# A change to a kernel

A Trainium2 kernel in raw Bass. Each change is traced through the code before it is run; then its result is given, and at the end why.

## The inputs

From the reference program:

~~~python
kernel_name = 'mk_macaron_d1_jaxref_r8_82bf64'
_drawn_inputs = setup_inputs
def setup_inputs(seed: int=0):
    np.random.seed(seed)
    _w = jnp.asarray
    def _L0_attn_setup():
        import jax, jax.numpy as jnp
        import numpy as np
        GAMMA = 0.96875
        H = 128
        B = 4
        L = 256
        key = jax.random.key(seed)
        k0, k1, k2, k3, k4 = jax.random.split(key, 5)
        x = jax.random.normal(k0, (B, L, H), dtype=jnp.float32)
        weight_q = jax.random.normal(k1, (H, H), dtype=jnp.float32) / H
        weight_k = jax.random.normal(k2, (H, H), dtype=jnp.float32) / H
        weight_v = jax.random.normal(k3, (H, H), dtype=jnp.float32) / H
        theta = jax.random.normal(k4, (H,), dtype=jnp.float32) / H
        return {'x': x, 'weight_q': weight_q, 'weight_k': weight_k, 'weight_v': weight_v, 'theta': theta}
    _L0_attn_in = _L0_attn_setup()
    def _L0_ffn_setup():
        import jax, jax.numpy as jnp
        import numpy as np
        B, S, D, H, E, F, K = (2, 128, 128, 16, 8, 512, 2)
        EPS = 1e-05
        def _layernorm(x, g, b):
            mu = jnp.mean(x, axis=-1, keepdims=True)
            var = jnp.mean(jnp.square(x - mu), axis=-1, keepdims=True)
            return (x - mu) * jax.lax.rsqrt(var + EPS) * g + b
        key = jax.random.key(seed)
        ks = jax.random.split(key, 12)
        w = lambda k, shape: jax.random.normal(k, shape, dtype=jnp.float32) * 0.02
        return {'x': jax.random.normal(ks[0], (B, S, D), dtype=jnp.float32), 'ln1_g': jnp.ones((D,), jnp.float32), 'ln1_b': jnp.zeros((D,), jnp.float32), 'ln2_g': jnp.ones((D,), jnp.float32), 'ln2_b': jnp.zeros((D,), jnp.float32), 'Wq': w(ks[1], (D, D)), 'Wk': w(ks[2], (D, D)), 'Wv': w(ks[3], (D, D)), 'Wo': w(ks[4], (D, D)), 'Wg': w(ks[5], (D, E)), 'W1': w(ks[6], (E, D, F)), 'b1': jnp.zeros((E, F), jnp.float32), 'W2': w(ks[7], (E, F, D)), 'b2': jnp.zeros((E, D), jnp.float32)}
    _L0_ffn_in = _L0_ffn_setup()
    _d = {'L0_attn_x': _L0_attn_in['x'], 'L0_attn_weight_q': _L0_attn_in['weight_q'], 'L0_attn_weight_k': _L0_attn_in['weight_k'], 'L0_attn_weight_v': _L0_attn_in['weight_v'], 'L0_attn_theta': _L0_attn_in['theta'], 'L0_ffn_ln1_g': _L0_ffn_in['ln1_g'], 'L0_ffn_ln1_b': _L0_ffn_in['ln1_b'], 'L0_ffn_ln2_g': _L0_ffn_in['ln2_g'], 'L0_ffn_ln2_b': _L0_ffn_in['ln2_b'], 'L0_ffn_Wq': _L0_ffn_in['Wq'], 'L0_ffn_Wk': _L0_ffn_in['Wk'], 'L0_ffn_Wv': _L0_ffn_in['Wv'], 'L0_ffn_Wo': _L0_ffn_in['Wo'], 'L0_ffn_Wg': _L0_ffn_in['Wg'], 'L0_ffn_W1': _L0_ffn_in['W1'], 'L0_ffn_b1': _L0_ffn_in['b1'], 'L0_ffn_W2': _L0_ffn_in['W2'], 'L0_ffn_b2': _L0_ffn_in['b2']}
    _x0 = _d['L0_attn_x']
    _d['L0_attn_x'] = jax.random.normal(jax.random.fold_in(jax.random.key(seed), 1), (4, 1024, 128), dtype=_x0.dtype)
    del _x0
    return _d
def setup_inputs(seed=0):
    import zlib
    import numpy as np
    out = dict(_drawn_inputs(seed))
    spreads = {'L0_ffn_ln1_g': (1.0, 0.6),
     'L0_ffn_ln1_b': (0.0, 0.8),
     'L0_ffn_ln2_g': (1.0, 0.6),
     'L0_ffn_ln2_b': (0.0, 0.737),
     'L0_ffn_b1': (0.0, 0.799),
     'L0_ffn_b2': (0.0, 0.444)}
    factors = {'L0_ffn_Wq': 8.0, 'L0_ffn_Wk': 8.0, 'L0_ffn_Wv': 8.0, 'L0_ffn_Wo': 8.0, 'L0_ffn_W1': 3.011}
    for name, (base, spread) in spreads.items():
        noise = np.random.default_rng([zlib.crc32(name.encode()), seed]).standard_normal(out[name].shape)
        drawn = base * np.exp(spread * noise) if base else spread * noise
        out[name] = jnp.asarray(drawn.astype(out[name].dtype))
    for name, factor in factors.items():
        out[name] = (out[name] * factor).astype(out[name].dtype)
    return out
~~~

## The kernel

This version passes the check below. Parts that the changes do not touch are left out, as marked.

~~~python
from contextlib import ExitStack
import concourse.bass as bass
from concourse import mybir
ALU = mybir.AluOpType
ACT = mybir.ActivationFunctionType
F32 = mybir.dt.float32
I32 = mybir.dt.int32
BF16 = mybir.dt.bfloat16
AX = mybir.AxisListType
P = 128
D = 128
BATCH, SEQ = 4, 1024
TOK = BATCH * SEQ
TILES = TOK // P
CHUNKS = TILES // 4
HEADS, DH = 16, 8
GH = 4
GROUPS = BATCH * HEADS // GH
PAIRS = GH // 2
KT = SEQ // P
ROWS = 64
EXPERTS, FF = 8, 512
FB = FF // P
BLOCKS = EXPERTS * FB
# ... lines 25 to 30 stand in the diff
AT_PLACE, AT_WEIGHT = D, D + 1
CLEARS = 52
# ... lines 33 to 39 stand in the diff
Q_PARTS = (0, 0, 1, 1, 0, 2)
K_PARTS = (0, 1, 0, 1, 2, 0)
MAX_ROW = 8 * len(Q_PARTS)
SCORE_ROWS = MAX_ROW + 3
C_IDENT, C_MASK, C_ROW, C_COL, C_RANK = 0, 128, 256, 384, 385
# ... lines 45 to 51 stand in the diff
C_SPARE = C_DEST + 2 * KT
C_END = C_SPARE + 2 * MOE_TILES
# ... lines 54 to 61 left out
def asides(g):
    jobs = {}
# ... lines 64 to 67 left out
        jobs[3] = ("nm", g, 1)
    if g + 1 < GROUPS:
        jobs[12] = ("nm", g + 1, 0)
    b, gi = mixed_batch(g), g % 4
    if b is not None and gi < 2:
        c = 2 * b + gi
# ... lines 74 to 84 stand in the diff
        order += [(layer, "turn", 0), (layer, "turn", 1)]
        order += [(layer, what, c) for c in range(2) for what in ("k", "q", "v")]
        for g in range(-1, GROUPS):
            jobs = asides(g)
            for s in range(16):
                if g >= 0:
                    order += [(layer, "s", g, s, 0), (layer, "s", g, s, 1)]
                if s in jobs:
# ... lines 93 to 99 stand in the diff
    for layer in range(2):
# ... lines 101 to 108 left out
        order.append((layer, "ctx", GROUPS - 1, 1))
# ... lines 110 to 116 stand in the diff
def m_bank(i):
    return 2 + 2 * (i % 2)
class Chain:
    def __init__(self, eng, sem, apart=None):
        self.eng, self.sem, self.n, self.base, self.apart = eng, sem, 0, 0, apart
    def link(self, ins):
        self.mark(ins)
        self.need()
    def mark(self, ins):
        self.n += 1
        ins.then_inc(self.sem, 1)
    def need(self):
        self.eng.wait_ge(self.sem, self.base + self.n)
        if self.apart and not isinstance(self.base, int):
            self.apart()
# ... lines 132 to 138 left out
def macaron(nc, x_in, small_in, w, out):
    with ExitStack() as ctx:
        def sb(name, shape, dt=F32):
            return ctx.enter_context(nc.sbuf_tensor(name, shape, dt))
        def sem(name):
            return ctx.enter_context(nc.semaphore(name))
        x = sb("x", [P, TILES * D])
        qkv = sb("qkv", [P, 3 * TILES * D])
        cx = qkv[:, 0:TILES * D]
# ... lines 148 to 150 left out
        wqkv_sb, wo_sb, wg_sb, rw_sb, tab = (part[n] for n in ("wqkv", "wo", "wg", "rw", "table"))
        cols = part["cols"]
        ident_b = sb("ident_b", [P, P], BF16)
        st = sb("st", [P, TILES * 6])
        mean = sb("mean", [P, TILES])
        var = sb("var", [P, TILES])
        rstd = sb("rstd", [P, TILES])
        rstd2 = sb("rstd2", [P, TILES])
        shift = sb("shift", [P, TILES])
# ... lines 160 to 166 stand in the diff
        mv2 = sb("mv2", [P, 4, 2])
        rs2 = sb("rs2", [P, 4])
        var2 = sb("var2", [P, 4])
        inverse_root = sb("inverse_root", [P, 4])
        gate = sb("gate", [P, 10, KT, EXPERTS])
        gs = sb("gs", [P, 10, KT])
        pos = sb("pos", [P, KT, EXPERTS])
        before = sb("before", [P, KT, EXPERTS])
        carry = sb("carry", [P, EXPERTS])
        counts = sb("counts", [P, EXPERTS])
        place = sb("place", [P, KT, 2])
        idx = sb("idx", [P, TILES, 2], I32)
        listed = sb("listed", [1, 2, MOE_TILES], I32)
        ones = sb("ones", [P, P])
        wt = [sb(f"wt{i}", [P, W_ROW]) for i in range(NWT)]
        xt = [sb(f"xt{i}", [P, 2, WIDE]) for i in range(NWT)]
# ... lines 183 to 200 left out
        with ExitStack() as phase:
            def at_(name, shape, dt=F32):
                return phase.enter_context(nc.sbuf_tensor(name, shape, dt))
# ... lines 204 to 207 left out
        with ExitStack() as phase:
            def at_(name, shape, dt=F32):
                return phase.enter_context(nc.sbuf_tensor(name, shape, dt))[:, :]
# ... lines 211 to 218 left out
        raw = [qkv[:, 9216 + 512 * i:9728 + 512 * i] for i in range(2)]
# ... lines 220 to 226 stand in the diff
        nm_dram = nc.dram_tensor("nm_scratch", [2, 48, P], BF16, kind="Internal").ap()
        ps = ctx.enter_context(nc.psum_tensor("ps", [P, 8, 512], F32))
        ident = tab[:, C_IDENT:C_IDENT + P]
        x_loaded = [sem(f"x_loaded{i}") for i in range(X_LOADS)]
# ... lines 231 to 237 left out
        s_filled, s_taken = sem("s_filled"), sem("s_taken")
        max_filled, max_taken = sem("max_filled"), sem("max_taken")
# ... lines 240 to 242 left out
        stack_loaded = [sem(f"stack_loaded{i}") for i in range(3)]
        neg_ready, nm_ready, nm_written = sem("neg_ready"), sem("nm_ready"), sem("nm_written")
        nm_stacked = [sem(f"nm_stacked{i}") for i in range(2)]
        x2_ready, x_halved, ln_ready, zn2_ready = (sem("x2_ready"), sem("x_halved"), sem("ln_ready"),
# ... lines 247 to 252 stand in the diff
        xt_loaded = [sem(f"xt_loaded{i}") for i in range(NWT)]
        mx_turned, mx_ready, h_filled, gelu_done, y_filled, my_ready, y_ready = (
            sem("mx_turned"), sem("mx_ready"), sem("h_filled"), sem("gelu_done"), sem("y_filled"),
            sem("my_ready"), sem("y_ready"))
# ... lines 257 to 274 left out
        def _(sp):
# ... lines 276 to 327 left out
            def clear_rows(pieces):
                if pieces[0] == 0:
                    sp.wait_ge(stacks_clear, 1)
                for i in pieces:
                    sp.dma_start(rows_dram.rearrange("(p a) d -> p (a d)", p=P)[:, i * CLEAR:(i + 1) * CLEAR],
# ... lines 333 to 351 stand in the diff
                    for k in range(2):
# ... lines 353 to 373 left out
        def _(pool):
# ... lines 375 to 416 left out
            def split_chunk(layer, c):
                for a, name in ((0, "k"), (1, "q")):
                    pool.wait_ge(s_taken, S_SLOT[layer, name, c] + 1)
# ... lines 420 to 426 stand in the diff
                                              rstd[:, t:t + 1], ALU.subtract, ALU.mult)
# ... lines 428 to 434 stand in the diff
            def norm2(layer, c):
                n, b = layer * CHUNKS + c, c // 2
                pool.wait_ge(ln_ready, n + 1)
                chain.link(pool.tensor_scalar(var2[:, :], mv2[:, :, 1], EPS, None, ALU.add))
                chain.link(pool.tensor_tensor(rs2[:, :], var2[:, :], inverse_root[:, :], ALU.pow))
                if layer * BATCH + b >= 2:
                    pool.wait_ge(scattered[b % 2], 16 * 2 * KT * ((layer * BATCH + b) // 2))
                for j in range(4):
                    last = pool.tensor_scalar(zn2[:, b % 2, 0, c % 2 * 4 + j, 0:D], x2[:, j * D:(j + 1) * D],
                                              mv2[:, j, 0:1], rs2[:, j:j + 1], ALU.subtract, ALU.mult)
                last.then_inc(zn2_ready, 1)
                pool.wait_ge(zn2_ready, n + 1)
                some = slice(c % 2 * 4, c % 2 * 4 + 4)
                pool.tensor_copy(zn2[:, b % 2, 1, some, 0:D], zn2[:, b % 2, 0, some, 0:D])
                pool.tensor_scalar(zn2[:, b % 2, :, some, AT_PLACE],
                                   tab[:, C_DEST:C_DEST + 2 * KT].rearrange("p (k t) -> p k t", k=2)[:, :, some],
                                   float(2 * layer * TOK + b), None, ALU.add).then_inc(row_ready, 1)
            def add_before(layer, b):
# ... lines 453 to 458 stand in the diff
                                                  ALU.add))
                pool.tensor_tensor(carry[:, :], before[:, KT - 1, :], gate[:, 8, KT - 1, :],
                                   ALU.add).then_inc(before_ready, 1)
            def scatter(layer, b, tiles):
                pool.wait_ge(placed, layer * BATCH + b + 1)
                pool.wait_ge(row_ready, 2 * (layer * BATCH + b + 1))
                if layer == 0:
                    pool.wait_ge(rows_clear, 16 * CLEARS)
                for t in tiles:
                    for k in range(2):
# ... lines 469 to 476 stand in the diff
                        pool.indirect_dma_start(
                            y_dram, bass.IndirectOffsetOnAxis(ap=goes[n % NY][:, h:h + 1], axis=0),
                            ysb[n % NY][:, h, :], None).then_inc(y_sent[n % NY], 16)
            def attend(layer):
# ... lines 481 to 483 left out
                for g in range(-1, GROUPS):
# ... lines 485 to 501 left out
                    if b is not None and gi == 3:
# ... lines 503 to 513 stand in the diff
                    pool.tensor_tensor(rqd[u].rearrange("p (b t) -> p b t", b=BATCH),
                                       rq[u].rearrange("p (b t) -> p b t", b=BATCH),
                                       tab[:, C_ROW:C_ROW + P].unsqueeze(1).broadcast_to([P, BATCH, P]),
                                       ALU.mult).then_inc(rqd_ready, 1)
# ... lines 518 to 532 left out
        def _(act):
# ... lines 534 to 602 left out
            def attend(layer):
                for g in range(-1, GROUPS):
                    G, jobs = layer * GROUPS + g, asides(g)
                    for s in range(16):
# ... lines 607 to 612 left out
                        for u in range(GH):
# ... lines 614 to 621 left out
                                act.wait_ge(pv_done, step - 2)
# ... lines 623 to 637 stand in the diff
                        act.wait_ge(y_filled, n - 1)
# ... lines 639 to 647 stand in the diff
                std(3)
# ... lines 649 to 689 left out
        def _(dve):
# ... lines 691 to 729 left out
            def context(layer, g, half):
                i = M_SLOT[layer, "ctx", g, half]
                dve.wait_ge(max_filled, i + 1)
                src = ps[:, m_bank(i), :].rearrange("p (t h n) -> p t h n", t=4, h=GH)
                rd = rden[:, half, :].rearrange("p (t h) -> p t h", t=4)
                chain.link(dve.reciprocal(rd, src[:, :, :, DH]))
                tile = (g // 4) * KT + 4 * half
                dst = cx[:, tile * D:(tile + 4) * D].rearrange("p (t n) -> p t n", t=4)
                dve.tensor_tensor(dst[:, :, g % 4 * 32:g % 4 * 32 + 32].rearrange("p t (h n) -> p t h n", h=GH),
                                  src[:, :, :, 0:DH], rd.unsqueeze(3).broadcast_to([P, 4, GH, DH]),
                                  ALU.mult).then_inc(max_taken, 1)
# ... lines 741 to 755 left out
            def attend(layer):
                for g in range(-1, GROUPS):
                    for s in range(16):
# ... lines 759 to 766 left out
                        if s == 4 and g >= 1:
                            context(layer, g - 1, 1)
# ... lines 769 to 781 stand in the diff
                    return
# ... lines 783 to 793 left out
                if gi == 3 and s < 5:
# ... lines 795 to 806 stand in the diff
            def ln2_mean(layer, c):
                chain.need()
                if layer or c:
                    dve.wait_ge(zn2_ready, layer * CHUNKS + c)
                for j in range(4):
                    last = dve.bn_aggr(mv2[:, j, :], st2[:, j, :])
                last.then_inc(ln_ready, 1)
# ... lines 814 to 820 stand in the diff
                    dve.tensor_tensor(gate[:, 1], gate[:, 0], wide(0), ALU.subtract).then_inc(lm_ready, 1)
# ... lines 822 to 874 left out
                elif k in (19, 20):
                    chain.need()
# ... lines 877 to 883 stand in the diff
                    link = dve.tensor_tensor(gate[:, 7], gate[:, 4 if k == 22 else 6], gate[:, 9], ALU.mult)
# ... lines 885 to 887 left out
                else:
                    chain.need()
                    dve.tensor_copy(idx[:, b * KT:(b + 1) * KT, :], place[:, :, :]).then_inc(placed, 1)
# ... lines 891 to 927 stand in the diff
                    n = first + i
# ... lines 929 to 941 stand in the diff
                        dve.wait_ge(y_sent[n % NY], 32 * (n // NY))
# ... lines 943 to 947 left out
                    for h in range(2):
# ... lines 949 to 960 stand in the diff
                        dve.wait_ge(y_loaded[c // 2], 32 * (layer + 1))
                    xs = x[:, :].rearrange("p (b c d) -> p b c d", b=BATCH, c=KT)[:, :, c, :]
# ... lines 963 to 1035 left out
        def _(pe):
            mm = pe.matmul
            def turn4(bank, src):
                for j in range(4):
                    last = pe.transpose(ps[:, bank, j * P:(j + 1) * P], src[:, j * P:(j + 1) * P], ident)
                return last
# ... lines 1042 to 1051 left out
            def aside(layer, job):
# ... lines 1053 to 1097 left out
                elif what == "pre":
                    pe.wait_ge(before_ready, layer * BATCH + job[1] + 1)
                    bank = s_slot(layer, *job)
                    to = ps[:, bank, 0:KT * EXPERTS]
                    mm(to, tab[:, C_EARLIER:C_EARLIER + P], gate[:, 8].rearrange("p t e -> p (t e)"), start=True,
                       stop=False)
# ... lines 1104 to 1109 stand in the diff
                    g, half = job[1:]
# ... lines 1111 to 1120 left out
            def score(layer, g, s, u):
                G = layer * GROUPS + g
# ... lines 1123 to 1165 left out
            def attend(layer):
# ... lines 1167 to 1186 left out
                            turn_context(layer, g, 0)
# ... lines 1188 to 1214 stand in the diff
                def down(i):
                    n = first + i
                    pe.wait_ge(gelu_done, FB * (n + 1))
                    if n >= 2:
# ... lines 1219 to 1238 stand in the diff
                    pe.wait_ge(rz_ready, c + 1)
# ... lines 1240 to 1293 left out
def constants():
# ... lines 1295 to 1302 left out
    t[:, C_RANK:C_RANK + EXPERTS] = EXPERTS - np.arange(EXPERTS)
# ... lines 1304 to 1309 stand in the diff
    t[:, C_SPARE:C_SPARE + 2 * MOE_TILES] = (1 + 4 * TOK + SLOTS * np.arange(MOE_TILES)[None, :, None]
# ... lines 1311 to 1342 left out
~~~

## The check

Each version is built for the chip and then run in the instruction-level simulator with its race detector on. The run must end, and the outputs must be finite and agree with the reference within bounds. A version can fail by a data race, a semaphore race, a deadlock, NaN or inf, wrong values, a read of memory that it has not written, or a refusal by the build. The simulator fills memory that was never written with NaN and refuses most reads of bytes that still belong to an earlier tile.

## Change 1, to the kernel above

~~~diff
--- before.py
+++ after.py
@@ -25,6 +25,8 @@
 X_LOADS = 4
 SLOTS = 256
 MOE_TILES = (2 * TOK + EXPERTS * (SLOTS - 1)) // SLOTS
+EARLY = -(-(2 * (TOK - SEQ) - EXPERTS * (SLOTS - 1)) // SLOTS)
+REST = MOE_TILES - EARLY
 REGION = TOK
 ROOM = EXPERTS * REGION + MOE_TILES * SLOTS
 WIDE = D + 2
@@ -33,7 +35,7 @@
 CLEAR = ROOM * WIDE // P // CLEARS
 W_B1, W_B2, W_ROW = 2 * FF, 2 * FF + FB, 2 * FF + FB + D
 NWT = 5
-NY = 4
+NY = 8
 EPS = 1e-5
 SCALE = float(DH) ** -0.5
 GAMMA = 0.96875
@@ -45,7 +47,8 @@
 C_EARLIER = C_RANK + EXPERTS
 C_BASE = C_EARLIER + P
 C_STEPS = C_BASE + EXPERTS
-C_UPTO = C_STEPS + REGION // SLOTS
+C_FULL = C_STEPS + REGION // SLOTS
+C_UPTO = C_FULL + REGION // SLOTS
 C_TILE = C_UPTO + EXPERTS * EXPERTS
 C_FIRST = C_TILE + MOE_TILES
 C_DEST = C_FIRST + MOE_TILES
@@ -74,11 +77,18 @@
         jobs.update({0: ("cx", c), 2: ("wo", c), 13: ("zt", c), 15: ("lg", c)})
     if b is not None and gi == 2:
         jobs[13] = ("pre", b)
+    if g == GROUPS - 1:
+        jobs[1] = ("cnt",)
+        jobs[14] = ("cx", CHUNKS - 2)
     return jobs
 def mixed_batch(g):
     return g // 4 - 1 if g >= 4 else None
-TAIL = (("cx", CHUNKS - 2), ("cx", CHUNKS - 1), ("wo", CHUNKS - 2), ("wo", CHUNKS - 1), ("zt", CHUNKS - 2),
-        ("zt", CHUNKS - 1), ("lg", CHUNKS - 2), ("lg", CHUNKS - 1), ("pre", BATCH - 1), ("cnt",))
+LAST = CHUNKS - 1
+LATE = (("wo", LAST - 1), ("cx", LAST), ("wo", LAST), ("zt", LAST - 1), ("lg", LAST - 1), ("zt", LAST),
+        ("lg", LAST), ("pre", BATCH - 1), ("cnt",))
+LATE_AT = {0: LATE[2:3], 1: LATE[3:4], 2: LATE[4:5], 3: LATE[5:6], 4: LATE[6:7], 7: LATE[7:9]}
+def late(layer, job):
+    return layer * len(LATE) + LATE.index(job)
 def score_slots():
     order = []
     for layer in range(2):
@@ -93,7 +103,6 @@
                     order.append((layer,) + jobs[s])
                 if g >= 0:
                     order += [(layer, "s", g, s, 2), (layer, "s", g, s, 3)]
-        order += [(layer,) + job for job in TAIL]
     return {key: i for i, key in enumerate(order)}
 def max_slots():
     order = []
@@ -110,7 +119,7 @@
     return {key: i for i, key in enumerate(order)}
 S_SLOT = score_slots()
 M_SLOT = max_slots()
-S_LAST = [S_SLOT[layer, "cnt"] + 1 for layer in range(2)]
+S_LAST = [S_SLOT[layer, "s", GROUPS - 1, 15, 3] + 1 for layer in range(2)]
 M_LAST = [M_SLOT[layer, "ctx", GROUPS - 1, 1] + 1 for layer in range(2)]
 def s_bank(i):
     return RING[i % len(RING)]
@@ -160,7 +169,7 @@
         sd = sb("sd", [P, TILES])
         ta = sb("ta", [P, TILES])
         tb = sb("tb", [P, TILES])
-        wo_out, x2 = (sb(n, [P, 512])[:, :] for n in ("wo_out", "x2"))
+        wo_out, x2, x2b = (sb(n, [P, 512])[:, :] for n in ("wo_out", "x2", "x2b"))
         cxt, mtf = ([sb(f"{n}{i}", [P, 512])[:, :] for i in range(2)] for n in ("cxt", "mtf"))
         zn2 = sb("zn2", [P, 2, 2, KT, WIDE])
         st2 = sb("st2", [P, 4, 6])
@@ -220,7 +229,7 @@
         left = qkv[:, 10240:10752]
         az = [qkv[:, 10752 + 512 * i:11264 + 512 * i] for i in range(2)]
         y_sb = qkv[:, 0:2 * TILES * D].rearrange("p (k c n) -> p k c n", k=2, c=KT)
-        plan = qkv[0:1, 6144:6144 + 8 * MOE_TILES * EXPERTS].rearrange("o (a n) -> o a n", a=8)
+        plan = qkv[0:1, 6144:6144 + 9 * MOE_TILES * EXPERTS].rearrange("o (a n) -> o a n", a=9)
         rows_dram = nc.dram_tensor("rows_scratch", [ROOM, WIDE], F32, kind="Internal").ap()
         y_dram = nc.dram_tensor("y_scratch", [1 + 2 * 2 * TOK + MOE_TILES * SLOTS, D], F32, kind="Internal").ap()
         part_dram = nc.dram_tensor("part_scratch", [2, BATCH, 2, 3, P, SEQ], BF16, kind="Internal").ap()
@@ -247,6 +256,8 @@
                                                    sem("zn2_ready"))
         lm_ready, ex_ready, chosen, before_ready, placed = (sem("lm_ready"), sem("ex_ready"), sem("chosen"),
                                                             sem("before_ready"), sem("placed"))
+        late_filled, root_ready, copied = sem("late_filled"), sem("root_ready"), sem("copied")
+        late_taken = [sem(f"late_taken{i}") for i in range(2)]
         scattered = [sem(f"scattered{i}") for i in range(2)]
         list_ready, rows_clear, row_ready = sem("list_ready"), sem("rows_clear"), sem("row_ready")
         wt_loaded = [sem(f"wt_loaded{i}") for i in range(NWT)]
@@ -333,19 +344,23 @@
                                  wt[0][:, 0:CLEAR]).then_inc(rows_clear, 16)
             def mix(layer):
                 first = layer * MOE_TILES
-                sp.wait_ge(list_ready, layer + 1)
+                sp.wait_ge(list_ready, 2 * layer + 1)
                 def row_of(i):
                     return sp.value_load(listed[0:1, 1, i:i + 1], min_val=0, max_val=ROOM - SLOTS)
                 def load(i):
                     n = first + i
                     if n >= NWT:
                         sp.wait_ge(y_ready, n - NWT + 1)
+                    if i == EARLY:
+                        sp.wait_ge(list_ready, 2 * layer + 2)
                     e = sp.value_load(listed[0:1, 0, i:i + 1], min_val=0, max_val=EXPERTS - 1)
                     sp.dma_start(wt[n % NWT][:, :], w[bass.ds(e, 1), :, :].rearrange("o p n -> (o p) n")
                                  ).then_inc(wt_loaded[n % NWT], 16)
                     if i == 0:
-                        for half in range(2):
-                            sp.wait_ge(scattered[half], 16 * 2 * KT * (layer * BATCH // 2 + BATCH // 2))
+                        sp.wait_ge(scattered[0], 16 * 2 * KT * (2 * layer + 2))
+                        sp.wait_ge(scattered[1], 16 * 2 * KT * (2 * layer + 1))
+                    if i == EARLY:
+                        sp.wait_ge(scattered[1], 16 * 2 * KT * (2 * layer + 2))
                     sp.dma_start(xt[n % NWT][:, :, :], rows_dram[bass.ds(row_of(i), SLOTS), :].rearrange(
                         "(p h) d -> p h d", h=2)).then_inc(xt_loaded[n % NWT], 16)
                 def load_sums(o):
@@ -420,7 +435,6 @@
                     pool.wait_ge(part_written, 32 * (layer * CHUNKS + c // 2 * 2))
                     parts(pool, chain, left, a, c % 2).then_inc(split_done[a], 1)
             def residual(layer, c):
-                n = layer * CHUNKS + c
                 for j in range(4):
                     t = 4 * c + j
                     last = pool.tensor_scalar(x2[:, j * D:(j + 1) * D], x[:, t * D:(t + 1) * D], mean[:, t:t + 1],
@@ -428,7 +442,7 @@
                 chain.link(last)
                 pool.wait_ge(s_taken, S_SLOT[layer, "wo", c] + 1)
                 pool.tensor_tensor(x2, x2, wo_out, ALU.add).then_inc(x2_ready, 1)
-                pool.wait_ge(x2_ready, n + 1)
+                pool.wait_ge(x2_ready, layer * (CHUNKS - 2) + c + 1)
                 chain.link(pool.tensor_scalar(wo_out, x2, 0.5, None, ALU.mult))
                 xs = x[:, c * 512:(c + 1) * 512]
                 pool.tensor_tensor(xs, xs, wo_out, ALU.add).then_inc(x_halved, 1)
@@ -453,6 +467,8 @@
                 pool.wait_ge(chosen, layer * BATCH + b + 1)
                 if b:
                     pool.wait_ge(s_filled, S_SLOT[layer, "pre", b - 1] + 1)
+                if b == BATCH - 1:
+                    pool.wait_ge(s_filled, S_SLOT[layer, "cnt"] + 1)
                 chain.link(pool.tensor_copy(before[:, 0, :], carry[:, :]))
                 for t in range(1, KT):
                     chain.link(pool.tensor_tensor(before[:, t, :], before[:, t - 1, :], gate[:, 8, t - 1, :],
@@ -469,8 +485,25 @@
                         pool.indirect_dma_start(
                             rows_dram, bass.IndirectOffsetOnAxis(ap=idx[:, b * KT + t, k:k + 1], axis=0),
                             zn2[:, b % 2, k, t, :], None).then_inc(scattered[b % 2], 16)
+            def root(layer, c):
+                n = layer * CHUNKS + c
+                pool.wait_ge(ln_ready, n + 1)
+                pool.wait_ge(zn2_ready, n)
+                chain.link(pool.tensor_scalar(var2[:, :], mv2[:, :, 1], EPS, None, ALU.add))
+                pool.tensor_tensor(rs2[:, :], var2[:, :], inverse_root[:, :], ALU.pow).then_inc(root_ready, 1)
             def send(layer):
+                b = BATCH - 1
+                root(layer, LAST - 1)
+                root(layer, LAST)
+                pool.tensor_scalar(zn2[:, b % 2, :, :, AT_PLACE],
+                                   tab[:, C_DEST:C_DEST + 2 * KT].rearrange("p (k t) -> p k t", k=2),
+                                   float(2 * layer * TOK + b), None, ALU.add).then_inc(row_ready, 2)
                 for i in range(MOE_TILES):
+                    if i == 5:
+                        add_before(layer, b)
+                    if i == 6:
+                        pool.wait_ge(copied, 2 * (layer + 1))
+                        scatter(layer, b, range(KT))
                     n = layer * MOE_TILES + i
                     pool.wait_ge(y_ready, n + 1)
                     for h in range(2):
@@ -503,11 +536,6 @@
                         scatter(layer, b, range(KT // 2, KT))
                     if chunk_of(g + 1) is not None:
                         normed(layer, chunk_of(g + 1))
-                for c in (CHUNKS - 2, CHUNKS - 1):
-                    residual(layer, c)
-                    norm2(layer, c)
-                add_before(layer, BATCH - 1)
-                scatter(layer, BATCH - 1, range(KT))
             def retain():
                 def one(c, u):
                     pool.wait_ge(rq_ready, c + 1)
@@ -623,15 +651,38 @@
                             act.activation(pbuf[:, step % 3, u, :], ps[:, s_bank(i), :], ACT.Exp,
                                            scale=SCALE).then_inc(s_taken, 1)
                 keep_context(layer, GROUPS - 1, 1)
-                for job in TAIL:
-                    if job[0] == "pre":
-                        expo(layer, BATCH - 1)
-                    aside(layer, job)
+            def late_aside(layer, job):
+                i = late(layer, job)
+                act.wait_ge(late_filled, i + 1)
+                bank = ps[:, i % 2, :]
+                what = job[0]
+                if what == "cx":
+                    ins = act.activation(cxt[job[1] % 2], bank, ACT.Copy)
+                elif what == "zt":
+                    ins = act.activation(mtf[job[1] % 2], bank, ACT.Identity, scale=cols[:, 2:3], bias=cols[:, 3:4])
+                elif what == "lg":
+                    half = job[1] % 2
+                    act.wait_ge(lm_ready, layer * BATCH + BATCH - 1)
+                    ins = act.activation(gate[:, 0, 4 * half:4 * half + 4, :],
+                                         bank[:, 0:4 * EXPERTS].rearrange("p (t e) -> p t e", t=4), ACT.Copy)
+                elif what == "pre":
+                    ins = act.activation(pos[:, :, :], bank[:, 0:KT * EXPERTS].rearrange("p (t e) -> p t e", t=KT),
+                                         ACT.Copy)
+                else:
+                    ins = act.activation(counts[:, :], bank[:, 0:EXPERTS], ACT.Copy)
+                ins.then_inc(late_taken[i % 2], 1)
+            def copy_rows(layer, c):
+                b, some = BATCH - 1, slice(c % 2 * 4, c % 2 * 4 + 4)
+                act.wait_ge(zn2_ready, layer * CHUNKS + c + 1)
+                act.activation(zn2[:, b % 2, 1, some, 0:D], zn2[:, b % 2, 0, some, 0:D], ACT.Copy).then_inc(copied, 1)
             def expo(layer, b):
                 act.wait_ge(lm_ready, layer * BATCH + b + 1)
                 act.activation(gate[:, 2, :, :], gate[:, 1, :, :], ACT.Exp).then_inc(ex_ready, 1)
             def mix(layer):
+                late_aside(layer, ("cx", LAST))
                 for i in range(MOE_TILES):
+                    if i == 6:
+                        expo(layer, BATCH - 1)
                     n = layer * MOE_TILES + i
                     act.wait_ge(wt_loaded[n % NWT], 16 * (n // NWT + 1))
                     if n >= 2:
@@ -639,9 +690,14 @@
                     for f in range(FB):
                         if f % 2 == 0:
                             act.wait_ge(h_filled, 2 * n + f // 2 + 1)
-                        act.activation(mh[n % 2][:, f, :], ps[:, 2 * (n % 2) + f // 2, f % 2 * SLOTS:f % 2 * SLOTS + SLOTS],
+                        act.activation(mh[n % 2][:, f, :], ps[:, 2 + 2 * (n % 2) + f // 2, f % 2 * SLOTS:f % 2 * SLOTS + SLOTS],
                                        ACT.Gelu_apprx_tanh, bias=wt[n % NWT][:, W_B1 + f:W_B1 + f + 1]
                                        ).then_inc(gelu_done, 1)
+                    for job in LATE_AT.get(i, ()):
+                        if job[0] != "wo":
+                            late_aside(layer, job)
+                    if i in (1, 3):
+                        copy_rows(layer, LAST - 1 if i == 1 else LAST)
             def retain():
                 act.wait_ge(theta_z, 1)
                 act.activation(cols[:, 6:7], cols[:, 5:6], ACT.Exp).then_inc(theta_e, 1)
@@ -769,13 +825,6 @@
                         if s == 12 and g >= 0:
                             context(layer, g, 0)
                         mix_early(layer, g, s)
-                context(layer, GROUPS - 1, 1)
-                for c in (CHUNKS - 2, CHUNKS - 1):
-                    ln2_stats(layer, c)
-                    ln2_mean(layer, c)
-                for k in range(GATE_STEPS):
-                    gate_step(layer, BATCH - 1, k)
-                list_tiles(layer)
             def mix_early(layer, g, s):
                 b, gi = mixed_batch(g), g % 4
                 if b is None:
@@ -795,12 +844,69 @@
                     gate_step(layer, b, 22 + s)
                 if gi == 2 and s == 15:
                     gate_step(layer, b, 21)
+                if g == GROUPS - 1 and s == 6:
+                    list_early(layer)
+                if g == GROUPS - 1 and s in (8, 9):
+                    centred(layer, LAST - 9 + s)
+            wide_x = {LAST - 1: x2, LAST: x2b}
+            def centred(layer, c):
+                dve.wait_ge(zn2_ready, layer * CHUNKS + LAST - 1)
+                for j in range(4):
+                    t = 4 * c + j
+                    last = dve.tensor_scalar(wide_x[c][:, j * D:(j + 1) * D], x[:, t * D:(t + 1) * D],
+                                             mean[:, t:t + 1], rstd[:, t:t + 1], ALU.subtract, ALU.mult)
+                if c == LAST:
+                    chain.mark(last)
+            def residual(layer, c):
+                i = late(layer, ("wo", c))
+                if c == LAST - 1:
+                    chain.need()
+                dve.wait_ge(late_filled, i + 1)
+                wide = wide_x[c]
+                ins = dve.tensor_tensor(wide, wide, ps[:, i % 2, :], ALU.add)
+                ins.then_inc(late_taken[i % 2], 1)
+                dve.wait_ge(late_taken[i % 2], i // 2 + 1)
+                for j in range(4):
+                    last = dve.bn_stats(st2[:, j, :], wide[:, j * D:(j + 1) * D])
+                chain.link(last)
+                for j in range(4):
+                    last = dve.bn_aggr(mv2[:, j, :], st2[:, j, :])
+                last.then_inc(ln_ready, 1)
+                xs = x[:, c * 512:(c + 1) * 512]
+                dve.scalar_tensor_tensor(out=xs, in0=wide, scalar=0.5, in1=xs, op0=ALU.mult,
+                                         op1=ALU.add).then_inc(x_halved, 1)
+            def rows_out(layer, c):
+                b = BATCH - 1
+                dve.wait_ge(root_ready, 2 * layer + c - LAST + 2)
+                dve.wait_ge(ln_ready, layer * CHUNKS + c + 1)
+                if c == LAST - 1:
+                    dve.wait_ge(scattered[b % 2], 16 * 2 * KT * (2 * layer + 1))
+                for j in range(4):
+                    last = dve.tensor_scalar(zn2[:, b % 2, 0, c % 2 * 4 + j, 0:D], wide_x[c][:, j * D:(j + 1) * D],
+                                             mv2[:, j, 0:1], rs2[:, j:j + 1], ALU.subtract, ALU.mult)
+                last.then_inc(zn2_ready, 1)
+            def late_work(layer, i):
+                b = BATCH - 1
+                if i == 0:
+                    residual(layer, LAST - 1)
+                if i == 1:
+                    rows_out(layer, LAST - 1)
+                    residual(layer, LAST)
+                if i == 2:
+                    rows_out(layer, LAST)
+                steps = {4: (0, 2), 5: (2, 9), 6: (9, 17), 7: (17, 21), 8: (21, 27)}
+                for k in range(*steps.get(i, (0, 0))):
+                    gate_step(layer, b, k)
+                if i == 8:
+                    list_counts(layer)
+                if i == 9:
+                    list_rest(layer)
             rank = tab[:, C_RANK:C_RANK + EXPERTS].unsqueeze(1).broadcast_to([P, KT, EXPERTS])
             base = tab[:, C_BASE:C_BASE + EXPERTS].unsqueeze(1).broadcast_to([P, KT, EXPERTS])
             def wide(i):
                 return gs[:, i, :].unsqueeze(2).broadcast_to([P, KT, EXPERTS])
             def ln2_stats(layer, c):
-                dve.wait_ge(x2_ready, layer * CHUNKS + c + 1)
+                dve.wait_ge(x2_ready, layer * (CHUNKS - 2) + c + 1)
                 for j in range(4):
                     last = dve.bn_stats(st2[:, j, :], x2[:, j * D:(j + 1) * D])
                 chain.mark(last)
@@ -814,7 +920,12 @@
             def gate_step(layer, b, k):
                 n = layer * BATCH + b
                 if k == 0:
-                    dve.wait_ge(s_taken, S_SLOT[layer, "lg", 2 * b + 1] + 1)
+                    if b < BATCH - 1:
+                        dve.wait_ge(s_taken, S_SLOT[layer, "lg", 2 * b + 1] + 1)
+                    else:
+                        for c in (LAST - 1, LAST):
+                            j = late(layer, ("lg", c))
+                            dve.wait_ge(late_taken[j % 2], j // 2 + 1)
                     link = dve.tensor_reduce(gs[:, 0, :], gate[:, 0], AX.X, ALU.max)
                 elif k == 1:
                     chain.need()
@@ -877,7 +988,11 @@
                     link = dve.scalar_tensor_tensor(out=zn2[:, b % 2, k - 19, :, AT_WEIGHT], in0=gs[:, 2 * k - 36, :],
                                                     scalar=0.5, in1=gs[:, 6, :], op0=ALU.mult, op1=ALU.mult)
                 elif k == 21:
-                    dve.wait_ge(s_taken, S_SLOT[layer, "pre", b] + 1)
+                    if b < BATCH - 1:
+                        dve.wait_ge(s_taken, S_SLOT[layer, "pre", b] + 1)
+                    else:
+                        j = late(layer, ("pre", b))
+                        dve.wait_ge(late_taken[j % 2], j // 2 + 1)
                     link = dve.tensor_tensor(gate[:, 9], pos[:, :, :], base, ALU.add)
                 elif k in (22, 24):
                     chain.need()
@@ -891,37 +1006,61 @@
                     return
                 chain.mark(link)
             GATE_STEPS = 27
-            def list_tiles(layer):
-                e, m = EXPERTS, MOE_TILES
-                dve.wait_ge(s_taken, S_SLOT[layer, "cnt"] + 1)
-                per = REGION // SLOTS
-                c = counts[0:1, :].unsqueeze(2).broadcast_to([1, e, per])
-                steps = tab[0:1, C_STEPS:C_STEPS + per].unsqueeze(1).broadcast_to([1, e, per])
-                upto = tab[0:1, C_UPTO:C_UPTO + e * e].rearrange("o (a b) -> o a b", a=e)
+            e = EXPERTS
+            per = REGION // SLOTS
+            upto = tab[0:1, C_UPTO:C_UPTO + e * e].rearrange("o (a b) -> o a b", a=e)
+            over = plan[:, 0, 0:e * per].rearrange("o (a b) -> o a b", a=e)
+            n_of, ends, used = plan[:, 1, 0:e], plan[:, 2, 0:e], plan[:, 8, 0:e]
+            part_n = plan[:, 3, 0:e * e].rearrange("o (a b) -> o a b", a=e)
+            to_do, ahead, low = plan[:, 6, 64:64 + e], plan[:, 6, 80:80 + e], plan[:, 7, 64:64 + e]
+            def tiles_of(first_step, compare):
+                chain.link(dve.tensor_tensor(over, counts[0:1, :].unsqueeze(2).broadcast_to([1, e, per]),
+                                             tab[0:1, first_step:first_step + per].unsqueeze(1)
+                                             .broadcast_to([1, e, per]), compare))
+                chain.link(dve.tensor_reduce(n_of, over, AX.X, ALU.add))
+            def running(n):
+                chain.link(dve.tensor_tensor(part_n, upto, n.unsqueeze(1).broadcast_to([1, e, e]), ALU.mult))
+                chain.link(dve.tensor_reduce(ends, part_n, AX.X, ALU.add))
+            def expert_rows(m, skip):
                 tile = tab[0:1, C_TILE:C_TILE + m]
-                first = tab[0:1, C_FIRST:C_FIRST + m]
-                over = plan[:, 0, 0:e * per].rearrange("o (a b) -> o a b", a=e)
-                n, ends = plan[:, 1, 0:e], plan[:, 2, 0:e]
-                part_n = plan[:, 3, 0:e * e].rearrange("o (a b) -> o a b", a=e)
                 past = plan[:, 4, 0:m * (e - 1)].rearrange("o (i a) -> o i a", i=m)
                 gone = plan[:, 5, 0:m * (e - 1)].rearrange("o (i a) -> o i a", i=m)
                 expert, row = plan[:, 6, 0:m], plan[:, 7, 0:m]
-                chain.link(dve.tensor_tensor(over, c, steps, ALU.is_gt))
-                chain.link(dve.tensor_reduce(n, over, AX.X, ALU.add))
-                chain.link(dve.tensor_tensor(part_n, upto, n.unsqueeze(1).broadcast_to([1, e, e]), ALU.mult))
-                chain.link(dve.tensor_reduce(ends, part_n, AX.X, ALU.add))
                 chain.link(dve.tensor_tensor(past, ends[:, 0:e - 1].unsqueeze(1).broadcast_to([1, m, e - 1]),
                                              tile.unsqueeze(2).broadcast_to([1, m, e - 1]), ALU.is_le))
-                chain.link(dve.tensor_reduce(expert, past, AX.X, ALU.add))
-                chain.link(dve.tensor_tensor(gone, past, n[:, 0:e - 1].unsqueeze(1).broadcast_to([1, m, e - 1]),
+                dve.tensor_reduce(expert, past, AX.X, ALU.add)
+                chain.link(dve.tensor_tensor(gone, past, skip[:, 0:e - 1].unsqueeze(1).broadcast_to([1, m, e - 1]),
                                              ALU.mult))
                 chain.link(dve.tensor_reduce(row, gone, AX.X, ALU.add))
-                chain.link(dve.scalar_tensor_tensor(out=row, in0=row, scalar=-float(SLOTS), in1=first, op0=ALU.mult,
-                                                    op1=ALU.add))
+                chain.link(dve.scalar_tensor_tensor(out=row, in0=row, scalar=-float(SLOTS),
+                                                    in1=tab[0:1, C_FIRST:C_FIRST + m], op0=ALU.mult, op1=ALU.add))
                 chain.link(dve.scalar_tensor_tensor(out=row, in0=expert, scalar=float(REGION), in1=row,
                                                     op0=ALU.mult, op1=ALU.add))
-                dve.tensor_copy(listed[:, 0, :], expert)
-                dve.tensor_copy(listed[:, 1, :], row).then_inc(list_ready, 1)
+                return expert, row
+            def list_early(layer):
+                dve.wait_ge(s_taken, S_SLOT[layer, "cnt"] + 1)
+                tiles_of(C_FULL, ALU.is_ge)
+                running(n_of)
+                expert, row = expert_rows(EARLY, n_of)
+                dve.tensor_copy(listed[:, 0, 0:EARLY], expert)
+                dve.tensor_copy(listed[:, 1, 0:EARLY], row).then_inc(list_ready, 1)
+                chain.link(dve.tensor_tensor(low, ends, n_of, ALU.subtract))
+                dve.tensor_scalar(low, low, float(EARLY), None, ALU.min)
+                chain.link(dve.tensor_scalar(ends, ends, float(EARLY), None, ALU.min))
+                chain.link(dve.tensor_tensor(used, ends, low, ALU.subtract))
+            def list_counts(layer):
+                j = late(layer, ("cnt",))
+                dve.wait_ge(late_taken[j % 2], j // 2 + 1)
+                tiles_of(C_STEPS, ALU.is_gt)
+                dve.tensor_tensor(ahead[:, 0:e - 1], n_of[:, 0:e - 1], used[:, 1:e], ALU.subtract)
+                chain.link(dve.tensor_tensor(to_do, n_of, used, ALU.subtract))
+                running(to_do)
+            def list_rest(layer):
+                expert, row = expert_rows(REST, ahead)
+                chain.link(dve.scalar_tensor_tensor(out=row, in0=used[:, 0:1].broadcast_to([1, REST]),
+                                                    scalar=float(SLOTS), in1=row, op0=ALU.mult, op1=ALU.add))
+                dve.tensor_copy(listed[:, 0, EARLY:MOE_TILES], expert)
+                dve.tensor_copy(listed[:, 1, EARLY:MOE_TILES], row).then_inc(list_ready, 1)
             def mix(layer):
                 first = layer * MOE_TILES
                 def take_turned(i):
@@ -929,13 +1068,13 @@
                     dve.wait_ge(mx_turned, n + 1)
                     if n >= 2:
                         dve.wait_ge(h_filled, 2 * n - 2)
-                    dve.tensor_scalar(mx[n % 2][:, :], ps[:, 6 + n % 2, 0:SLOTS], cols[:, 2:3], cols[:, 3:4],
+                    dve.tensor_scalar(mx[n % 2][:, :], ps[:, 2 + 2 * (n % 2), 0:SLOTS], cols[:, 2:3], cols[:, 3:4],
                                       ALU.mult, ALU.add).then_inc(mx_ready, 1)
                 def take_down(i):
                     n = first + i
                     dve.wait_ge(y_filled, n + 1)
                     chain.link(dve.tensor_tensor(
-                        my[n % 2][:, :, :], ps[:, 4 + n % 2, 0:SLOTS].rearrange("p (h d) -> p h d", h=2),
+                        my[n % 2][:, :, :], ps[:, 6 + n % 2, 0:SLOTS].rearrange("p (h d) -> p h d", h=2),
                         wt[n % NWT][:, W_B2:W_B2 + D].unsqueeze(1).broadcast_to([P, 2, D]), ALU.add))
                     dve.nop(nofuse=True).then_inc(my_ready, 1)
                     if n >= NY:
@@ -949,12 +1088,14 @@
                         last = dve.tensor_scalar(ysb[n % NY][:, h, :], my[n % 2][:, h, :],
                                                  xt[n % NWT][:, h, AT_WEIGHT:AT_WEIGHT + 1], None, ALU.mult)
                     last.then_inc(y_ready, 1)
+                context(layer, GROUPS - 1, 1)
                 take_turned(0)
                 for i in range(MOE_TILES + 1):
                     if i + 1 < MOE_TILES:
                         take_turned(i + 1)
                     if i >= 1:
                         take_down(i - 1)
+                    late_work(layer, i)
                 dve.wait_ge(x_halved, CHUNKS * (layer + 1))
                 for c in range(KT):
                     if c % 2 == 0:
@@ -1104,6 +1245,7 @@
                     mm(to, ones[:, :], before[:, :, :].rearrange("p t e -> p (t e)"), start=False,
                        stop=True).then_inc(s_filled, 1)
                 elif what == "cnt":
+                    pe.wait_ge(before_ready, layer * BATCH + BATCH - 1)
                     bank = s_slot(layer, *job)
                     mm(ps[:, bank, 0:EXPERTS], ones[:, :], carry[:, :], start=True, stop=True).then_inc(s_filled, 1)
                 else:
@@ -1188,27 +1330,67 @@
                 for s in (14, 15):
                     for part in range(2):
                         weigh(layer, GROUPS - 1, s, part)
+                pe.wait_ge(s_taken, S_LAST[layer])
+                late_aside(layer, ("wo", LAST - 1))
                 turn_context(layer, GROUPS - 1, 1)
-                for job in TAIL:
-                    aside(layer, job)
+                late_aside(layer, ("cx", LAST))
+            def late_aside(layer, job):
+                i = late(layer, job)
+                if i >= 2:
+                    pe.wait_ge(late_taken[i % 2], i // 2)
+                bank, what = i % 2, job[0]
+                if what == "cx":
+                    c = job[1]
+                    pe.wait_ge(max_taken, M_SLOT[layer, "ctx", GROUPS - 1, 1] + 1)
+                    last = turn4(bank, cx[:, c * 512:(c + 1) * 512])
+                elif what == "wo":
+                    c = job[1]
+                    if c == LAST:
+                        j = late(layer, ("cx", c))
+                        pe.wait_ge(late_taken[j % 2], j // 2 + 1)
+                    else:
+                        pe.wait_ge(s_taken, S_SLOT[layer, "cx", c] + 1)
+                    for j in range(4):
+                        last = mm(ps[:, bank, j * P:(j + 1) * P], cxt[c % 2][:, j * P:(j + 1) * P], wo_sb[:, :],
+                                  start=True, stop=True)
+                elif what == "zt":
+                    c = job[1]
+                    pe.wait_ge(zn2_ready, layer * CHUNKS + c + 1)
+                    for j in range(4):
+                        last = pe.transpose(ps[:, bank, j * P:(j + 1) * P],
+                                            zn2[:, c // 2 % 2, 0, c % 2 * 4 + j, 0:D], ident)
+                elif what == "lg":
+                    c = job[1]
+                    j = late(layer, ("zt", c))
+                    pe.wait_ge(late_taken[j % 2], j // 2 + 1)
+                    for j in range(4):
+                        last = mm(ps[:, bank, j * EXPERTS:(j + 1) * EXPERTS], mtf[c % 2][:, j * P:(j + 1) * P],
+                                  wg_sb[:, :], start=True, stop=True)
+                elif what == "pre":
+                    pe.wait_ge(before_ready, layer * BATCH + BATCH)
+                    to = ps[:, bank, 0:KT * EXPERTS]
+                    mm(to, tab[:, C_EARLIER:C_EARLIER + P], gate[:, 8].rearrange("p t e -> p (t e)"), start=True,
+                       stop=False)
+                    last = mm(to, ones[:, :], before[:, :, :].rearrange("p t e -> p (t e)"), start=False, stop=True)
+                else:
+                    last = mm(ps[:, bank, 0:EXPERTS], ones[:, :], carry[:, :], start=True, stop=True)
+                last.then_inc(late_filled, 1)
             def mix(layer):
                 first = layer * MOE_TILES
                 def turn_in(i):
                     n = first + i
                     pe.wait_ge(xt_loaded[n % NWT], 16 * (n // NWT + 1))
                     if n >= 2:
-                        pe.wait_ge(mx_ready, n - 1)
+                        pe.wait_ge(gelu_done, FB * (n - 1))
                     for h in range(2):
-                        last = pe.transpose(ps[:, 6 + n % 2, h * P:(h + 1) * P], xt[n % NWT][:, h, 0:D], ident)
+                        last = pe.transpose(ps[:, 2 + 2 * (n % 2), h * P:(h + 1) * P], xt[n % NWT][:, h, 0:D], ident)
                     last.then_inc(mx_turned, 1)
                 def up(i):
                     n = first + i
                     pe.wait_ge(mx_ready, n + 1)
                     pe.wait_ge(wt_loaded[n % NWT], 16 * (n // NWT + 1))
-                    if n >= 2:
-                        pe.wait_ge(gelu_done, FB * (n - 1))
                     for f in range(FB):
-                        last = mm(ps[:, 2 * (n % 2) + f // 2, f % 2 * SLOTS:f % 2 * SLOTS + SLOTS],
+                        last = mm(ps[:, 2 + 2 * (n % 2) + f // 2, f % 2 * SLOTS:f % 2 * SLOTS + SLOTS],
                                   wt[n % NWT][:, f * P:(f + 1) * P], mx[n % 2][:, :], start=True, stop=True)
                         if f % 2:
                             last.then_inc(h_filled, 1)
@@ -1219,20 +1401,21 @@
                         pe.wait_ge(my_ready, n - 1)
                     for h in range(2):
                         for f in range(FB):
-                            last = mm(ps[:, 4 + n % 2, h * D:(h + 1) * D], mh[n % 2][:, f, h * P:(h + 1) * P],
+                            last = mm(ps[:, 6 + n % 2, h * D:(h + 1) * D], mh[n % 2][:, f, h * P:(h + 1) * P],
                                       wt[n % NWT][:, FF + f * P:FF + (f + 1) * P], start=(f == 0),
                                       stop=(f == FB - 1))
                     last.then_inc(y_filled, 1)
-                pe.wait_ge(s_taken, S_LAST[layer])
                 pe.wait_ge(max_taken, M_LAST[layer])
                 turn_in(0)
                 for i in range(MOE_TILES + 1):
+                    if i < MOE_TILES:
+                        up(i)
                     if i + 1 < MOE_TILES:
                         turn_in(i + 1)
-                    if i < MOE_TILES:
-                        up(i)
                     if i >= 1:
                         down(i - 1)
+                    for job in LATE_AT.get(i, ()):
+                        late_aside(layer, job)
             def retain():
                 pe.wait_ge(x_final, TILES)
                 def turn_z(c, u, first=False):
@@ -1304,6 +1487,7 @@
     t[:, C_EARLIER:C_EARLIER + P] = i[:, None] < i[None, :]
     t[:, C_BASE:C_BASE + EXPERTS] = REGION * np.arange(EXPERTS)
     t[:, C_STEPS:C_STEPS + REGION // SLOTS] = SLOTS * np.arange(REGION // SLOTS)
+    t[:, C_FULL:C_FULL + REGION // SLOTS] = SLOTS * np.arange(1, REGION // SLOTS + 1)
     t[:, C_UPTO:C_UPTO + EXPERTS * EXPERTS] = np.tril(np.ones((EXPERTS, EXPERTS))).reshape(-1)
     t[:, C_TILE:C_TILE + MOE_TILES] = np.arange(MOE_TILES)
     t[:, C_FIRST:C_FIRST + MOE_TILES] = SLOTS * np.arange(MOE_TILES)
~~~

### Trace

1. The hunks, in order.
   - EARLY, REST, NY 4 to 8, and a C_FULL table.
   - Asides "cnt" (s=1) and "cx" 6 (s=14) at g=15. TAIL becomes LATE with LATE_AT, and S_LAST moves.
   - Buffer x2b, a ninth `plan` row, and semaphores late_filled, late_taken[2], root_ready, copied.
   - SP waits for two lists. Pool's `residual` count and `add_before` wait change, and `root` and `send` take the tail.
   - ACT gets late_aside, copy_rows, and h banks 2-5.
   - DVE gets list_early, centred, residual, rows_out, late_work, and y banks 6-7.
   - PE gets late_aside in banks 0 and 1, and a new mix order. The constants gain C_FULL.

2. Sizes. MOE_TILES = 10232//256 = 39. EARLY = ceil((6144-2040)/256) = 17 and REST = 22. Three batches always give at least 17 full tiles. `plan` ends at 6144+9*312 = 8952, below `raw` at 9216. Within a row of 312, `over` needs 128 and `past` needs 119 or 154. `to_do` at 64 and `ahead` at 80 lie past `expert`, which needs 22. The contents of qkv 4096:9216 during g=15 are set in omitted lines, so that overlap cannot be settled. x2b adds 2 KiB. The ysb allocation is omitted, so no space total can be formed.

3. Is the second list right? For expert x the row is REGION*x + 256*(i - sum over a<x of (n[a]-used[a]) + used[x]). The sum telescopes to n[a]-used[a+1], plus used[0], which is what `ahead` and the last `scalar_tensor_tensor` give. Tiles past the end fall to expert 7 with rows inside ROOM. `low` is written unmarked, but the following marked `ends` instruction is waited for before `used`, on the same FIFO queue. The values hold.

4. Does the early count see a stable carry? PE waits `before_ready` 4*layer+3. Pool's batch-3 `add_before` waits for the "cnt" slot in s_filled before changing carry. ACT writes counts, and list_early waits for that s_taken. The late count follows before_ready 4*layer+4, whose increment sits on the carry instruction.

5. Late banks. Indices are 0..8, then 9..17. PE waits `late_taken[i % 2]` >= i//2. Index 2 waits for 1, index 9 (bank 1) for 4 (indices 1, 3, 5, 7), and index 10 for 5 (0, 2, 4, 6, 8). DVE raises it for "wo" and ACT for the others, but each fill waits for the previous taker, so the increments are ordered. Index 0 follows the S_LAST wait.

6. Mix banks. turn_in uses 2 or 4, after `gelu_done` FB*(n-1), so tile n-2 is read. up(n) overwrites that bank only after mx_ready n+1, the read by DVE. down uses 6 or 7 after my_ready n-1. The first use follows M_LAST, hence context(15,1), hence ACT's keep_context. The sharing is closed.

7. Start-up order. PE does wo6, turn_context, cx7, then turn_in(0). DVE starts with context, ACT with late cx7. PE's cx7 needs max_taken from that context, which comes before DVE waits on mx_turned. At PE i=0, wo7 needs cx7 taken and DVE residual(6), which follows only take_turned(1); turn_in(1) precedes wo7. At i=1, zt6 needs rows_out(6), which needs take_down(0); down(0) precedes zt6. At i=2, rows_out(7) needs pool's root(7), after ln_ready and zn2_ready. No cycle.

8. Router order. lg7 at PE and ACT i=4 feeds steps 0 and 1 at DVE i=4. expo stands before gelu(6). A DVE wait for it at i=5 needs only gelu(5), whose up needs take_turned(5), done at DVE i=4. PE's "pre" at i=7 waits for pool's add_before, which waits for chosen. Steps below 21 end at DVE i=7, and that trip needs only turn_in(8) and down(6), both before "pre". Step 21 follows at i=8.

9. Does pool block the output ring? Pool stops at i=6 until `placed`, raised by step 26 at DVE i=8. By then take_down has reached tile 7. Layer 0 has no y_sent wait below n=8; in layer 1, tile i=7 needs only the tile before i=0. Tile 8 comes at DVE i=9. NY=8 is exactly enough.

10. SP. load(17) waits `list_ready` 2*layer+2, after y_ready of tile 12, and DVE writes the list at i=9. The early wt[0] load overwrites the clearing source; pool's scatter(0,...) waited rows_clear before the add_before chain leading to this list, so it is ordered. The early rows need batches 0 to 2: scattered[0] at two batches and scattered[1] at one. Batch 3 scatters lie beyond each expert's earlier count, so they miss the full tiles read meanwhile; addresses are disjoint though no semaphore orders them.

11. zn2 and statistics. Does `send` write AT_PLACE while batch 1's scatter still reads zn2 half 1? root(LAST) waits zn2_ready layer*8+7, raised by rows_out(6), which waited `scattered[1]`. Closed. mv2 is rewritten in residual(7) after root_ready; rs2 is rewritten after zn2_ready. The batch-3 scatter waits placed, row_ready and copied 2*(layer+1), covering DVE, pool and ACT writers.

12. x2 and counters. centred(6) waits zn2_ready layer*8+6, after pool's last x2 read. Its marked successor is needed in residual(6). x2_ready now rises 6 per layer, and both printed waits use CHUNKS-2. x_halved still totals 8. The ACT wait guarding wo_out is omitted.

13. Weighing. No printed line gives a certain fault. The riskiest access is the tile read of rows_dram beside the batch-3 scatter, closed by EARLY counting only full tiles and by the `C_FULL` comparison. Doubt remains over the omitted aliasing of `plan` and over space. The forecast is a pass.

Verdict before the run: it passes the check (chance of passing: 77 in 100).

### Result

The version passed the check. It also gave the right result on a Trainium2 chip.

## Why change 1 passed

A near version deadlocked:

~~~text
DeadlockException: Deadlock detected!
simulate(): machine quiescent with 50 timeline(s) still parked — deadlock:
  core 0 I-10048: parked on SemWait { wait: SyncWait { sync_type: semaphore, id: 117, ant_name: Some("s_filled"), wait_mode: sem_ge_imm, wait_value: Some(1439), wait_reg: None }, receive_overhead_ns: 8 }
  core 0 I-15262: parked on SemWait { wait: SyncWait { sync_type: semaphore, id: 134, ant_name: Some("x2_ready"), wait_mode: sem_ge_imm, wait_value: Some(9), wait_reg: None }, receive_overhead_ns: 7 }
[cut]
~~~

From that version to this one:

~~~diff
--- before.py
+++ after.py
@@ -436,5 +436,4 @@
                     parts(pool, chain, left, a, c % 2).then_inc(split_done[a], 1)
             def residual(layer, c):
-                n = layer * CHUNKS + c
                 for j in range(4):
                     t = 4 * c + j
@@ -444,5 +443,5 @@
                 pool.wait_ge(s_taken, S_SLOT[layer, "wo", c] + 1)
                 pool.tensor_tensor(x2, x2, wo_out, ALU.add).then_inc(x2_ready, 1)
-                pool.wait_ge(x2_ready, n + 1)
+                pool.wait_ge(x2_ready, layer * (CHUNKS - 2) + c + 1)
                 chain.link(pool.tensor_scalar(wo_out, x2, 0.5, None, ALU.mult))
                 xs = x[:, c * 512:(c + 1) * 512]
@@ -908,5 +907,5 @@
                 return gs[:, i, :].unsqueeze(2).broadcast_to([P, KT, EXPERTS])
             def ln2_stats(layer, c):
-                dve.wait_ge(x2_ready, layer * CHUNKS + c + 1)
+                dve.wait_ge(x2_ready, layer * (CHUNKS - 2) + c + 1)
                 for j in range(4):
                     last = dve.bn_stats(st2[:, j, :], x2[:, j * D:(j + 1) * D])
~~~

The easiest place to break was the count of `x2_ready`. The change takes chunks 6 and 7 away from Pool's `residual`. The DVE `residual` that replaces it raises `late_taken`, `ln_ready` and `x_halved`, but never `x2_ready`. Each layer therefore raises it `CHUNKS - 2` = 6 times, not 8.

Both remaining waits follow that count. They are Pool's `pool.wait_ge(x2_ready, layer * (CHUNKS - 2) + c + 1)` and the same expression in `ln2_stats`. In layer 1 at chunk 0 they ask for 7, which is what six increments of layer 0 plus the one just issued give.

The near version asked for `layer * CHUNKS + c + 1` = 9 in both places. The semaphore stands at 7, and Pool would have to pass its own wait before it could issue the next increment, so neither waiter is ever released. I-15262 is parked on `x2_ready` with wait value 9. The message does not name its engine, and both differing lines give 9 there. The `s_filled` wait for 1439 is likely downstream of this.

The rule comes from the code: a cumulative wait must use the number of increments per layer. In layer 0 the old and new expressions agree, so the fault appears only in layer 1. The version with 7 passed in the simulator and gave the right result on the chip.

The trace in hindsight. The forecast was right. Step 12 decided it: `x2_ready` rises 6 per layer, both waits use `CHUNKS-2`, and `x_halved` still totals 8 from Pool's six and DVE's two.

Step 9 is false in "NY=8 is exactly enough". When Pool stops at i=6 it has sent tiles 0 to 5. Tile 7, the last that DVE takes down before `placed`, needs tile 7-NY sent, so any ring of two or more slots lets DVE through there.

Step 2 left the aliasing of `plan` and the space total to omitted lines, and step 12 left the `wo_out` guard there. The build succeeded, which settles the space. The simulator reported no race over `plan` or `wo_out`, and the chip result was right.

To carry over. When some iterations of a loop move to another engine's routine that does not raise the old semaphore, recount its increments per layer and compute every remaining cumulative wait for the second layer, since the first layer can agree with both counts.
